# A change to a kernel

A Trainium2 kernel in Tile. Each change is traced through the code before it is run; then its result is given, and at the end why.

## The inputs

The reference program's inputs, by name, type and shape:

~~~text
L0_attn_x: float32 [4, 1024, 128]
L0_attn_W_in: float32 [128, 512]
L0_attn_conv_w: float32 [256, 4]
L0_attn_conv_b: float32 [256]
L0_attn_W_xproj: float32 [256, 40]
L0_attn_W_dt: float32 [8, 256]
L0_attn_b_dt: float32 [256]
L0_attn_A_log: float32 [256, 16]
L0_attn_D: float32 [256]
L0_attn_W_out: float32 [256, 128]
L0_ffn_wg: float32 [128, 8]
L0_ffn_w1: float32 [8, 128, 512]
L0_ffn_b1: float32 [8, 512]
L0_ffn_w2: float32 [8, 512, 128]
L0_ffn_b2: float32 [8, 128]
L1_attn_Wq: float32 [128, 128]
L1_attn_Wk: float32 [128, 128]
L1_attn_Wv: float32 [128, 128]
L1_attn_Wo: float32 [128, 128]
L1_attn_Wf1: float32 [128, 8]
L1_attn_Wf2: float32 [8, 128]
L1_attn_Wg1: float32 [128, 8]
L1_attn_Wg2: float32 [8, 128]
L1_attn_norm_weight: float32 [128]
L1_ffn_phi_w: float32 [2048, 128]
L1_ffn_phi_b: float32 [2048]
L1_ffn_expert_w: float32 [64, 128, 128]
L1_ffn_expert_b: float32 [64, 128]
~~~

## The kernel

This version passes the check below. Parts that the changes do not touch are left out, as marked.

~~~python
from contextlib import ExitStack
from types import SimpleNamespace
import concourse.bass as bass
import concourse.tile as tile
from concourse import mybir
from concourse._compat import with_exitstack
from concourse.masks import make_identity, make_upper_triangular
F32 = mybir.dt.float32
I32 = mybir.dt.int32
BF16 = mybir.dt.bfloat16
AF = mybir.ActivationFunctionType
ALU = mybir.AluOpType
AX = mybir.AxisListType
PSUM = bass.MemoryType.PSUM
DRAM = bass.MemoryType.DRAM
P = 128
B, S, D = 4, 1024, 128
T = B * S
NT = T // P
EPS = 1e-5
E, K, H, CAP = 8, 2, 512, 1024
NHC = H // P
NSLOT = E * CAP
NSB = NSLOT // P
DI, DS, DC, DR = 256, 16, 4, 8
# ... lines 26 to 31 stand in the diff
NH, HD = 16, 8
GO = 32
ENGINES = {
    mybir.EngineType.PE, mybir.EngineType.DVE, mybir.EngineType.Activation,
    mybir.EngineType.Pool,
}
COLS = {}
_n = 0
for _name, _w in (
    ("b1", E * NHC),
    ("conv_b", NC),
    ("b_dt", NC),
    ("D", NC),
    ("A_log", NC * DS),
    ("norm_w", 1),
):
    COLS[_name] = slice(_n, _n + _w)
    _n += _w
NCOLS = _n
@with_exitstack
def macaron_kernel(ctx: ExitStack, tc: tile.TileContext, a: dict, out: bass.AP):
    nc = tc.nc
    const = ctx.enter_context(tc.tile_pool(name="const", bufs=1))
    small = ctx.enter_context(tc.tile_pool(name="small", bufs=2))
    dram = ctx.enter_context(tc.tile_pool(name="dram", bufs=1, space=DRAM))
    x = const.tile([P, NT, D], F32, name="x")
    x_in = a["x"].rearrange("b (j p) d -> p (b j) d", p=P)
    for j in range(0, NT, 4):
        nc.sync.dma_start(out=x[:, j : j + 4, :], in_=x_in[:, j : j + 4, :])
    def load(name, shape, pool=const, eng=nc.scalar):
        t = pool.tile(shape, F32, name=name, tag=name)
        eng.dma_start(out=t, in_=a[name])
        return t
    cols = load("cols", [P, NCOLS])
    wg = load("wg", [D, E])
# ... lines 67 to 81 left out
    def ln_begin(tag):
        return (
            const.tile([P, NT, 2], F32, name=f"mv{tag}"),
            const.tile([P, NT], F32, name=f"rstd{tag}"),
            const.tile([P, NT], F32, name=f"nmr{tag}"),
# ... lines 87 to 95 left out
        )
    def ln_stats(ln, j0, n=4):
        ln_sums(ln, j0, n)
        ln_eps(ln, j0, n)
    def ln_pow(ln, j0, n=4):
        js = slice(j0, j0 + n)
        nc.gpsimd.tensor_tensor(
            ln[1][:, js], ln[1][:, js], half_t.to_broadcast([P, n]), ALU.pow
        )
    def ln_minus(ln, j0, n=4):
        mv, rstd, nmr = ln
        js = slice(j0, j0 + n)
        nc.vector.scalar_tensor_tensor(
            nmr[:, js], mv[:, js, 0], -1.0, rstd[:, js], ALU.mult, ALU.mult
        )
    def ln_root(ln, j0, n=4):
        ln_pow(ln, j0, n)
        ln_minus(ln, j0, n)
    def ln_group(ln, j0):
        ln_stats(ln, j0)
        ln_root(ln, j0)
    def ln_stats_act(ln, j0, n=4):
        mv, rstd, nmr = ln
        js = slice(j0, j0 + n)
        junk = small.tile([P, D], F32, name="junk")
# ... lines 121 to 126 stand in the diff
            )
        nc.scalar.activation(
            rstd[:, js], mv[:, js, 1], AF.Identity, bias=eps_t, scale=1.0 / D
        )
    def ln_root_pool(ln, j0, n=4):
        _, rstd, nmr = ln
        js = slice(j0, j0 + n)
        nc.gpsimd.tensor_tensor(
            rstd[:, js], rstd[:, js], half_t.to_broadcast([P, n]), ALU.pow
        )
        nc.gpsimd.tensor_tensor(nmr[:, js], nmr[:, js], rstd[:, js], ALU.mult)
    def ln_pieces(ln, j):
        yield
        ln_sums(ln, j, 2)
        yield
        ln_sums(ln, j + 2, 2)
        ln_eps(ln, j)
        yield
        ln_pow(ln, j)
        yield
        yield
        ln_minus(ln, j)
        yield
        yield
        yield
# ... lines 152 to 156 left out
    def moe_routes(tag, tp):
        xn_d = dram.tile([T, D], F32, name=f"xn_d{tag}")
# ... lines 159 to 172 left out
        rev = iota("rev", [P, E], [[-1, E]], base=E)
        p1 = iota("p1", [P, 1], [[0, 1]], base=1, mult=1)
        spare = iota("spare", [P, NSB], [[P, NSB]], base=K * T + 1, mult=1)
        keep = tp.tile([P, E, K * NT], F32, name="keep")
        nc.gpsimd.memset(keep, 1.0)
        nc.gpsimd.memset(keep[:, :, 0:1], 0.0)
        mask = tp.tile([P, E, 1 + K * NT], BF16, name="mask")
        nc.gpsimd.iota(
            mask[:, :, 0:1], [[CAP // P, E], [0, 1]], base=0, channel_multiplier=0,
            allow_small_or_imprecise_dtypes=True,
        )
        m = tp.tile([P, K, NT], F32, name="m")
        t1 = tp.tile([P, NT], F32, name="t1")
        end = tp.tile([P, K, NT], F32, name="end")
        sc = tp.tile([P, NT, E], F32, name="sc")
        eq = tp.tile([P, NT, E], F32, name="eq")
        xn_v = xn_d.rearrange("(j p) d -> p j d", p=P)
        lgs = tp.tile([P, NT, E], F32, name="lgs")
        def tiles(j, ln, eng, xp, ps, tag=None):
            xn = xp.tile([P, 4, D], F32, name="xr")
            for i in range(4):
                ln_apply(xn[:, i, :], j + i, ln)
            yield
            pt = ps.tile([P, 4, P], F32, name="pt", tag=tag or "pt")
            for i in range(4):
                nc.tensor.transpose(pt[:, i, :], xn[:, i, :], ident)
            yield
            eng.dma_start(out=xn_v[:, j : j + 4, :], in_=xn)
# ... lines 201 to 212 stand in the diff
            bc = [P, w, E]
            rev_b = rev.unsqueeze(1).to_broadcast(bc)
            s_, q_ = lg, eq[:, js, :]
            for k in range(K):
                o = 1 + k * NT + js.start
                mk = mask[:, :, o : o + w].rearrange("p e j -> p j e")
                nc.vector.tensor_reduce(m[:, k, js], s_, AX.X, ALU.max)
                nc.vector.tensor_tensor(
                    q_, s_, m[:, k, js].unsqueeze(2).to_broadcast(bc), ALU.is_equal
                )
                nc.vector.tensor_tensor(q_, q_, rev_b, ALU.mult)
                nc.vector.tensor_reduce(t1[:, js], q_, AX.X, ALU.max)
                t1_b = t1[:, js].unsqueeze(2).to_broadcast(bc)
                nc.vector.tensor_tensor(mk, rev_b, t1_b, ALU.is_equal)
                if k + 1 < K:
                    nc.vector.scalar_tensor_tensor(
                        sc[:, js, :], mk, -1e30, s_, ALU.mult, ALU.add
                    )
                    s_ = sc[:, js, :]
                nc.vector.tensor_scalar(
                    end[:, k, js], t1[:, js], -float(CAP), float((E + 1) * CAP),
                    ALU.mult, ALU.add,
                )
        def slots(src, dest, gate):
            with ExitStack() as s1:
                sp = s1.enter_context(tc.tile_pool(name=f"rslot{tag}", bufs=1))
                wk = s1.enter_context(tc.tile_pool(name=f"rwork{tag}", bufs=4))
                ps1 = s1.enter_context(tc.tile_pool(name=f"rps1{tag}", bufs=1, space=PSUM))
                colp = ps1.tile([P, P], F32, name="colp")
                nc.scalar.copy(colp, col)
                C = K * NT
                tot = ps1.tile([P, E * C], F32, name="tot")
                nc.tensor.matmul(tot, ones, mask[:, :, 0:C], start=True, stop=True)
                pre = ps1.tile([P, E * C], F32, name="pre")
                nc.tensor.matmul(pre, tri, mask[:, :, 1:], start=True, stop=True)
                pos = sp.tile([P, E * C], F32, name="pos")
# ... lines 249 to 252 left out
                pos3 = pos.rearrange("p (e c) -> p e c", e=E)
                nc.vector.tensor_tensor(pos3, pos3, mask[:, :, 1:], ALU.mult)
                slot = sp.tile([P, C], F32, name="slot")
                nc.vector.tensor_reduce(
                    slot, pos.rearrange("p (e c) -> p c e", e=E), AX.X, ALU.add
# ... lines 258 to 287 left out
                        hv[:, :, 0, :], hi, col[:, cs].unsqueeze(2).to_broadcast(hb), ALU.mult
                    )
                    nc.scalar.activation(hv[:, :, 1, :], hi, AF.Copy, scale=p1)
                    for i in range(W):
                        nc.tensor.matmul(
                            inv, lo[:, i, :], hv[:, i, :, :],
                            start=(c0 + i == 0), stop=(c0 + i == C - 1),
                        )
                none = sp.tile([P, NSB], F32, name="none")
                nc.vector.tensor_scalar(none, inv[:, 1, :], 0.0, None, ALU.is_equal)
                nc.vector.tensor_tensor(none, none, spare, ALU.mult)
                row = sp.tile([P, NSB], F32, name="row")
                nc.scalar.copy(row, inv[:, 1, :])
                nc.vector.scalar_tensor_tensor(
                    row, inv[:, 0, :], float(P), row, ALU.mult, ALU.add
                )
                nc.vector.scalar_tensor_tensor(dest, row, -1.0, none, ALU.add, ALU.add)
                nc.vector.tensor_scalar(src, dest, T - 1, None, ALU.bitwise_and)
                d = sp.tile([P, NT], F32, name="d")
                nc.gpsimd.tensor_tensor(d, m[:, 1, :], m[:, 0, :], ALU.subtract)
                nc.scalar.activation(d, d, AF.Exp)
                g1 = sp.tile([P, NT], F32, name="g1")
                nc.gpsimd.tensor_scalar(g1, d, 1.0, 2.0, ALU.add, ALU.mult)
                nc.vector.reciprocal(gate[:, 0, :], g1)
                nc.vector.tensor_tensor(gate[:, 1, :], gate[:, 0, :], d, ALU.mult)
# ... lines 313 to 319 stand in the diff
            wk = s1.enter_context(tc.tile_pool(name=f"ework{tag}", bufs=3))
            ps = s1.enter_context(tc.tile_pool(name=f"eps{tag}", bufs=2, space=PSUM))
            psh = s1.enter_context(tc.tile_pool(name=f"epsh{tag}", bufs=4, space=PSUM))
            NBLK = NSB // 4
            gs, dTs, hTs, eos = {}, {}, {}, {}
            spacer = wk.tile([P, 1], F32, name="spacer")
            def gather(c):
                gs[c] = gp.tile([P, D], F32, name="g")
                nc.gpsimd.indirect_dma_start(
                    out=gs[c], out_offset=None, in_=xn_d,
                    in_offset=bass.IndirectOffsetOnAxis(ap=src[:, c : c + 1], axis=0),
                )
            def scatter(c):
                d = nc.gpsimd.indirect_dma_start(
                    out=y2_d,
                    out_offset=bass.IndirectOffsetOnAxis(ap=dest[:, c : c + 1], axis=0),
                    in_=eos[c // 4][:, c % 4, :], in_offset=None,
                )
                tc.declare_no_dep(d.ins, group=f"rows{tag}", reason="rows of their own")
                tc.add_to_no_dep_group(f"rows{tag}", d.ins)
            def turn(blk):
                pt = ps.tile([P, 4, P], F32, name="pt")
                for i in range(4):
                    nc.tensor.transpose(pt[:, i, :], gs.pop(blk * 4 + i), ident)
                dTs[blk] = wk.tile([P, 4 * P], F32, name="dT")
                nc.vector.tensor_copy(dTs[blk], pt.rearrange("p i q -> p (i q)"))
            def hidden(blk):
                e = blk * 4 * P // CAP
                dT = dTs.pop(blk)
# ... lines 349 to 358 left out
            def output(blk):
                e = blk * 4 * P // CAP
                hT = hTs.pop(blk)
                po = ps.tile([P, 4, D], F32, name="po")
# ... lines 363 to 394 left out
    def combine(gate, ln, n=2, tag=None):
        y_v = y2_d[: K * T, :].rearrange("(k j p) d -> p k j d", k=K, p=P)
        ys = {}
        def bring(j, yp):
            if j < NT:
# ... lines 400 to 440 left out
    def mamba_layer(ln, ln_next, first, route, rxp):
        HB = 512
        NJ = HB // P
        bc_d = dram.tile([B, 2, 2, DS, HB], F32, name="bc_d")
        with ExitStack() as s:
            wp = s.enter_context(tc.tile_pool(name="mw", bufs=1))
            xp = s.enter_context(tc.tile_pool(name="mx", bufs=2))
            bp = s.enter_context(tc.tile_pool(name="mb", bufs=2))
            tp = s.enter_context(tc.tile_pool(name="mtmp", bufs=2))
            wk = s.enter_context(tc.tile_pool(name="mwork", bufs=4))
            ps = s.enter_context(tc.tile_pool(name="mps", bufs=1, space=PSUM))
            psb = s.enter_context(tc.tile_pool(name="mpsb", bufs=1, space=PSUM))
# ... lines 453 to 455 left out
            w_x = load("w_x", [P, NC, XO[2] + DS], wp)
# ... lines 457 to 459 left out
            nc.scalar.dma_start(
                out=cw.rearrange("p k c -> p (k c)"), in_=a["conv_wT"].partition_broadcast(P)
            )
            for k in range(DC):
                nc.vector.tensor_tensor(cw[:, k, :], cw[:, k, :], w_in[:, :DI], ALU.mult)
            def col(name, c):
                i = COLS[name].start + c
                return cols[:, i : i + 1]
            A = wp.tile([P, NC * DS], F32, name="A")
            nc.scalar.activation(A, cols[:, COLS["A_log"]], AF.Exp)
            nc.vector.tensor_scalar(A, A, -1.0, None, ALU.mult)
            dg = wp.tile([P, NC, P], F32, name="dg")
            for c in range(NC):
                nc.vector.tensor_scalar(dg[:, c, :], ident, col("D", c), None, ALU.mult)
            xTs = [wp.tile([P, DC - 1 + S], F32, name=f"xT{i}") for i in range(2)]
            for t in xTs:
                nc.gpsimd.memset(t[:, 0 : DC - 1], 0.0)
            def prologue(b, h, r, ps=ps, tag="mm"):
                r.update(b=b, h=h)
                xT = xTs[b % 2]
                o = DC - 1 + h * HB
                xns = []
                for i in range(NJ):
                    g = b * (S // P) + h * NJ + i
                    xn = wk.tile([P, D], F32, name="xn")
# ... lines 485 to 496 stand in the diff
                pu = None
                for q in range(2 * NC + 1):
                    old, c = pu, q % NC
                    if q > 0:
                        if q <= NC:
                            nc.scalar.activation(
                                uc[:, q - 1, :], old, AF.Identity, bias=col("conv_b", q - 1)
                            )
                        else:
                            nc.scalar.copy(zs[:, q - 1 - NC, :], old)
                    if q < 2 * NC:
                        pu = ps.tile([P, HB], F32, name="pu", tag=tag)
                    if q < NC:
                        for k in range(DC):
                            nc.tensor.matmul(
                                pu, cw[:, k, c * P : (c + 1) * P],
                                xT[:, k + h * HB : k + h * HB + HB],
                                start=(k == 0), stop=(k == DC - 1),
                            )
                    elif q < 2 * NC:
                        nc.tensor.matmul(
                            pu, w_in[:, q * P : (q + 1) * P], xT[:, o : o + HB],
                            start=True, stop=True,
                        )
# ... lines 521 to 524 left out
                dbc = r["dbc"] = bp.tile([XO[2] + DS, HB], F32, name="dbc")
                pp = ps.tile([P, HB], F32, name="pp", tag=tag)
                for c in range(NC):
                    nc.tensor.matmul(
                        pp[: XO[2] + DS, :], w_x[:, c, :], uc[:, c, :],
# ... lines 530 to 532 left out
                nc.scalar.copy(dbc, pp[: XO[2] + DS, :])
                for i in range(2):
                    nc.sync.dma_start(
                        out=bc_d[b, h, i], in_=dbc[XO[1 + i] : XO[1 + i] + DS, :]
# ... lines 537 to 542 left out
                for c in range(NC + 1):
# ... lines 544 to 549 left out
                        )
                    if c < NC:
                        pd = ps.tile([P, HB], F32, name="pd", tag=tag)
                        nc.tensor.matmul(
                            pd, w_dt[:, c * P : (c + 1) * P], dbc[:DR, :],
                            start=True, stop=True,
                        )
                    yield
                nc.scalar.activation(e, e, AF.Exp, scale=-1.0)
                w = tp.tile([P, HB, NC], F32, name="w")
                nc.scalar.activation(w, e, AF.Identity, bias=one_t)
                yield
                l = tp.tile([P, HB, NC], F32, name="l")
                nc.scalar.activation(l, w, AF.Ln)
                yield
                nc.vector.scalar_tensor_tensor(w, w, -1.0, e, ALU.add, ALU.subtract)
                nc.vector.tensor_tensor(l, l, w, ALU.subtract)
                yield
                nc.vector.tensor_tensor(delta, delta, l, ALU.add)
                nc.vector.tensor_tensor(
                    du, delta, uc.rearrange("p c t -> p t c"), ALU.mult
                )
                r.update(zs=zs, uc=uc, delta=delta, du=du)
                yield
            one_t = wp.tile([P, 1], F32, name="one_t")
# ... lines 575 to 580 stand in the diff
                    r["C", n // NG] = wk.tile([P, NG, HB], F32, name="Cs", bufs=3)
                    nc.sync.dma_start(
# ... lines 583 to 589 stand in the diff
                    )
                else:
                    r["B", n] = psb.tile([P, HB], F32, name="pb")
                    o = XO[1]
                    nc.tensor.matmul(
                        r["B", n],
                        ident[o : o + DS, o + n : o + n + 1].to_broadcast([DS, P]),
# ... lines 597 to 603 stand in the diff
                    ALU.mult,
                )
            def decay(r, n):
                for c in range(NC):
                    dA = r["dA", n, c] = psa.tile([P, HB], F32, name="dA")
                    nc.scalar.activation(
                        dA, r["delta"][:, :, c], AF.Exp,
                        scale=A[:, c * DS + n : c * DS + n + 1],
                    )
            def scan(r, n):
                b, h = r["b"], r["h"]
                dBu = r.pop(("dBu", n))
                hst = r["h", n] = wk.tile([P, HB, NC], F32, name="hst")
                for c in range(NC):
                    nc.vector.tensor_tensor_scan(
                        hst[:, :, c], r.pop(("dA", n, c)), dBu[:, :, c],
                        0.0 if h == 0 else carry[b][:, c, n : n + 1],
                        ALU.mult, ALU.add,
                    )
            def keep(r, n):
                b = r["b"]
                if r["h"] == 0:
                    if n == 0:
                        carry[b] = xp.tile([P, NC, DS], F32, name="carry")
                    nc.scalar.copy(carry[b][:, :, n], r["h", n][:, HB - 1, :])
# ... lines 629 to 635 stand in the diff
                if n == 0:
                    r["py"] = psy.tile([P, NC, HB], F32, name="py")
                    for c in range(NC):
                        nc.tensor.matmul(
                            r["py"][:, c, :], dg[:, c, :], r["uc"][:, c, :],
                            start=True, stop=False,
                        )
                hc = r.pop(("hc", n))
                for c in range(NC):
                    nc.tensor.matmul(
                        r["py"][:, c, :], ident, hc[:, :, c], start=False, stop=(n == DS - 1)
                    )
            def epilogue(r):
                zs = r["zs"]
                nc.vector.tensor_tensor(zs, zs, r["py"], ALU.mult)
                yield
                yield
                po = ps.tile([P, NJ, D], F32, name="po", tag="mm")
                for i in range(NJ):
                    for c in range(NC):
                        nc.tensor.matmul(
                            po[:, i, :], zs[:, c, i * P : (i + 1) * P], w_out[:, c, :],
                            start=(c == 0), stop=(c == NC - 1),
                        )
                yield
                jj = r["b"] * (S // P) + r["h"] * NJ
                nc.vector.tensor_tensor(
# ... lines 663 to 672 stand in the diff
            rs = [{} for _ in halves]
            units = [(i, n) for i in range(len(halves)) for n in range(DS)]
            def at(f, k):
                if 0 <= k < len(units):
                    f(rs[units[k][0]], units[k][1])
            with tc.manual_schedule(engines=ENGINES):
                bring, pieces = first
                for j in range(0, 16, 4):
                    bring(j, wk)
                run(pieces(0, wk))
                others = (_ for j in range(4, NT, 4) for _ in pieces(j, wk))
                for _ in prologue(*halves[0], rs[0], psa, "dA"):
                    for _ in range(3):
                        next(others, None)
                run(others)
                for k in range(3):
                    at(fetch, k)
                at(feed, 0)
                at(feed, 1)
                at(decay, 0)
                at(decay, 1)
                LEAD = 5
                ahead, old, behind = (iter(()) for _ in range(3))
                for k in range(-LEAD, len(units) + 7):
                    if k % DS == DS - LEAD and (k + LEAD) // DS + 1 < len(rs):
                        i = (k + LEAD) // DS + 1
                        old, ahead = ahead, prologue(*halves[i], rs[i])
                    if k < 0:
                        next(ahead, None)
# ... lines 702 to 719 stand in the diff
    def soft_weights(pool):
        phiN = load("phiT", [D, NS], pool)
        pbc = pool.tile([P, NSC], F32, name="pbc")
        flag = pool.tile([1, 1], I32, name="flag")
        with (
            tc.tile_pool(name="fold", bufs=2) as wk,
            tc.tile_pool(name="foldp", bufs=2, space=PSUM) as ps,
        ):
            pb = wk.tile([NSC, P], F32, name="pb", bufs=1)
            nc.scalar.dma_start(out=pb, in_=a["phib"].rearrange("(c p) -> c p", p=P))
            ones = wk.tile([P, P], F32, name="ones", bufs=1)
            nc.gpsimd.memset(ones, 1.0)
            n2 = wk.tile([P, NS // 512], F32, name="n2", bufs=1)
            for q in range(NS // 512):
                qs = slice(q * 512, (q + 1) * 512)
                sq = wk.tile([P, 512], F32, name="sq")
                nc.scalar.activation(sq, phiN[:, qs], AF.Square)
                pn = ps.tile([P, 512], F32, name="pn")
                nc.tensor.matmul(pn, ones, sq, start=True, stop=True)
                nc.vector.tensor_reduce(n2[:, q : q + 1], pn, AX.X, ALU.max)
                pr = ps.tile([P, 512], F32, name="pr")
                nc.tensor.matmul(
                    pr, ident[:, D - 1 : D].to_broadcast([P, P]), phiN[:, qs],
                    start=True, stop=True,
                )
                nc.vector.tensor_tensor(phiN[:, qs], pr, phiN[:, qs], ALU.subtract)
            pt = ps.tile([P, 512], F32, name="pt", tag="pn")
            nc.tensor.transpose(pt[:, :NSC], pb, ident[:NSC, :NSC])
            nc.scalar.copy(pbc, pt[:, :NSC])
# ... lines 749 to 753 left out
            pc = ps.tile([P, 512], F32, name="pc", tag="pr")
# ... lines 755 to 760 left out
            nc.scalar.activation(pb, pb, AF.Copy, scale=-1.0)
            pb_d = dram.tile([1, NS], F32, name="pb_d")
            nc.sync.dma_start(out=pb_d.rearrange("o (c p) -> (o c) p", p=P), in_=pb)
# ... lines 764 to 782 left out
    def soft_bounded(phiN, phiM, pbc, ew, eb, tag, ln, first=None, rest=None, after=None, last=False, yp=None):
# ... lines 784 to 786 left out
        NK = 2 * NT
# ... lines 788 to 791 left out
        with ExitStack() as s:
            sp = s.enter_context(tc.tile_pool(name=f"soft{tag}", bufs=1))
# ... lines 794 to 797 left out
            wk = s.enter_context(tc.tile_pool(name=f"swk{tag}", bufs=4))
            psl = s.enter_context(tc.tile_pool(name=f"spl{tag}", bufs=2, space=PSUM))
            psm = s.enter_context(tc.tile_pool(name=f"spm{tag}", bufs=4, space=PSUM))
            xT = sp.tile([P, T], F32, name="xT")
            nc.gpsimd.memset(xT[96:P, :], 1.0)
            yt = sp.tile([P, NSC, D], F32, name="yt")
            nmh = sp.tile([P, NT, 2], F32, name="nmh")
            nm = sp.tile([P, NT], F32, name="nm")
# ... lines 806 to 819 left out
            def take(g):
                nc.scalar.copy(
                    xT[: D - 1, g * TB : (g + 1) * TB], pts.pop(g)[: D - 1, :TB]
                )
            def logits(k):
                j, hf = divmod(k, 2)
                l = ls[k] = psl.tile([P, HS], F32, name="l", tag="l")
                for q in range(2):
                    o = hf * HS + q * 512
                    nc.tensor.matmul(
                        l[:, q * 512 : (q + 1) * 512], xT[:, j * P : (j + 1) * P],
                        phiN[:, o : o + 512], start=True, stop=True,
                    )
                nc.vector.tensor_reduce(nmh[:, j, hf : hf + 1], l, AX.X, ALU.min)
            def expo(k):
                j, hf = divmod(k, 2)
                exs[k] = ep.tile([P, NG, PS], F32, name="ex", tag="e")
                nc.scalar.activation(
                    exs[k].rearrange("p n s -> p (n s)"), ls.pop(k), AF.Exp,
# ... lines 839 to 844 left out
            def weigh(k):
                dms[k] = dp.tile([P, NG, PS], F32, name="dm", tag="d")
                nc.gpsimd.tensor_tensor(
                    dms[k], exs.pop(k), sms.pop(k).unsqueeze(2).to_broadcast([P, NG, PS]),
                    ALU.mult,
                )
            def spread(k):
                j, hf = divmod(k, 2)
                dmf = dms.pop(k).rearrange("p n s -> p (n s)")
                for q in range(2):
                    if j == 0:
                        px[hf * 2 + q] = psm.tile([P, 512], F32, name="px", tag="m")
                    nc.tensor.matmul(
                        px[hf * 2 + q], xns[j // 4][:, j % 4, :],
                        dmf[:, q * 512 : (q + 1) * 512],
                        start=(j == 0), stop=(j == NT - 1),
                    )
            def maxima(j0, n):
# ... lines 863 to 866 left out
                mr = wk.tile([NT, P], F32, name="mr", bufs=2)
                nc.scalar.copy(mr[:n, :], pt[:n, :P])
# ... lines 869 to 872 left out
                nc.sync.dma_start(out=xT[D - 1 : D, ts], in_=nm_d[:, ts])
            mids = [{} for _ in range(NQ)]
            def mid_a(q):
                r = mids[q]
                xs = ep.tile([P, 4, P], F32, name="xs", tag="e")
                nc.vector.tensor_scalar(
                    xs.rearrange("p i q -> p (i q)"), px.pop(q), -33000.0, 65000.0,
# ... lines 880 to 921 left out
            def clogits(u):
                t, c = divmod(u, CS)
                pl = pls[u] = psl.tile([P, 2, TB], F32, name="pl", tag="l")
                for i in range(2):
                    nc.tensor.matmul(
                        pl[:, i, :], phiM[:, (2 * c + i) * P : (2 * c + i + 1) * P],
                        xT[:, t * TB : (t + 1) * TB], start=True, stop=True,
                    )
            def cexpo(u):
                t, c = divmod(u, CS)
                pl = pls.pop(u)
# ... lines 933 to 947 left out
            def denom(t):
                pd = psm.tile([P, TB], F32, name="pd", tag="m")
                nc.tensor.matmul(
                    pd, smod.rearrange("p g s -> p (g s)"), accs.pop(t), start=True, stop=True
# ... lines 952 to 959 left out
            def mix(u):
                t, c = divmod(u, CS)
                if c == 0:
                    pys[t] = psm.tile([P, TB], F32, name="py", tag="m")
                L = Ls.pop(u)
# ... lines 965 to 969 left out
                if c == CS - 1:
                    yTs[t] = dp.tile([P, TB], F32, name="yT", tag="d")
                    nc.scalar.copy(yTs[t], pys.pop(t))
            def finish(t):
                po = psm.tile([P, 4, P], F32, name="po", tag="m")
                yT = yTs.pop(t)
# ... lines 976 to 986 left out
            with tc.manual_schedule(engines=ENGINES):
# ... lines 988 to 1000 left out
                others = (_ for j in range(8, NT, 4) for _ in pieces(j, yp))
                for k in range(NK + CS * NB + XL + 3):
                    next(others, None)
                    if k < NK:
                        logits(k)
                        expo(k)
                        g, r = divmod(k, 8)
                        if 4 * (g + 1) < NT:
# ... lines 1009 to 1013 left out
                        elif r == 4:
                            maxima(0, NT - 4)
                    u = k - NK
                    if u == 0:
                        maxima(NT - 4, 4)
# ... lines 1019 to 1040 left out
    def soft_layer(phiT, ew, eb, tag, ln, after=None, last=False):
        with ExitStack() as s:
            sp = s.enter_context(tc.tile_pool(name=f"soft{tag}", bufs=1))
            xT = sp.tile([P, T], F32, name="xT")
            nc.gpsimd.memset(xT[96:P, :], 1.0)
            yt = sp.tile([P, NSC, D], F32, name="yt")
            mp = sp.tile([P, NT, PS], F32, name="mp")
            smod = group_sum(sp)
            with ExitStack() as s1:
                mid = s1.enter_context(tc.tile_pool(name=f"smid{tag}", bufs=1))
                xs = mid.tile([P, NS], F32, name="xs")
                with ExitStack() as s2:
                    d1 = s2.enter_context(tc.tile_pool(name=f"sd{tag}", bufs=3))
                    xnp = s2.enter_context(tc.tile_pool(name=f"sxn{tag}", bufs=3))
                    psx = s2.enter_context(
                        tc.tile_pool(name=f"spsx{tag}", bufs=1, space=PSUM)
                    )
                    ps = s2.enter_context(
                        tc.tile_pool(name=f"sps{tag}", bufs=2, space=PSUM)
# ... lines 1060 to 1064 left out
                    for j0 in range(0, NT, 4):
                        xn = xnp.tile([P, 4, D], F32, name="xn")
                        pt = ps.tile([P, HS], F32, name="pt", tag="l")
# ... lines 1068 to 1073 left out
                        nc.scalar.copy(
                            xT[: D - 1, j0 * P : (j0 + 4) * P], pt[: D - 1, : 4 * P]
                        )
                        for i in range(4):
                            j = j0 + i
                            mh = d1.tile([P, 2, PS], F32, name="mh")
                            for hf in range(2):
                                l = ps.tile([P, HS], F32, name="l", tag="l")
                                for q in range(2):
                                    o = hf * HS + q * 512
                                    nc.tensor.matmul(
                                        l[:, q * 512 : (q + 1) * 512],
                                        xT[:, j * P : (j + 1) * P],
# ... lines 1087 to 1114 left out
                                for q in range(2):
                                    o = hf * HS + q * 512
                                    nc.tensor.matmul(
                                        px[:, o : o + 512], xn[:, i, :],
                                        dmf[:, q * 512 : (q + 1) * 512],
                                        start=(j == 0), stop=(j == NT - 1),
# ... lines 1121 to 1129 left out
                ps = s1.enter_context(tc.tile_pool(name=f"smps{tag}", bufs=2, space=PSUM))
                xt = mid.tile([P, NSC, D], F32, name="xt")
                smv = mid.tile([P, NSC, 2], F32, name="smv")
                for c in range(0, NSC, 4):
                    pt = ps.tile([P, 4, P], F32, name="pt")
# ... lines 1135 to 1138 left out
                    nc.scalar.copy(xt[:, c : c + 4, :], pt)
# ... lines 1140 to 1146 left out
                for c in range(0, NSC, 4):
                    pt = ps.tile([P, 4, P], F32, name="pt")
# ... lines 1149 to 1159 left out
                    pe = ps.tile([P, 4, D], F32, name="pe")
# ... lines 1161 to 1170 left out
            with ExitStack() as s1:
                lp = s1.enter_context(tc.tile_pool(name=f"sl{tag}", bufs=2))
                wk = s1.enter_context(tc.tile_pool(name=f"swk{tag}", bufs=2))
# ... lines 1174 to 1178 left out
                def logits(t):
                    ts = slice(t * TB, (t + 1) * TB)
                    mr = wk.tile([P, 4, 4, PS], F32, name="mr")
                    nc.vector.tensor_copy(
                        mr, mp[:, t * 4 : t * 4 + 4, :].unsqueeze(2).to_broadcast([P, 4, 4, PS])
                    )
                    pm = psm.tile([P, TB], F32, name="pm", tag="m")
                    for i in range(4):
                        nc.tensor.matmul(
                            pm[:, i * P : (i + 1) * P],
                            mr[:, i, :, :].rearrange("p g s -> p (g s)"),
                            ident, start=True, stop=True,
                        )
                    mb = wk.tile([P, TB], F32, name="mb")
                    nc.scalar.copy(mb, pm)
                    L = lp.tile([P, NSC, TB], F32, name="L")
                    acc = wk.tile([P, 2, TB], F32, name="acc")
                    for c in range(0, NSC, 2):
                        pl = psl.tile([P, 2, TB], F32, name="pl")
                        for i in range(2):
                            nc.tensor.matmul(
                                pl[:, i, :], phiT[:, (c + i) * P : (c + i + 1) * P],
                                xT[:, ts], start=True, stop=True,
                            )
                        L2 = L[:, c : c + 2, :]
                        nc.vector.tensor_tensor(
                            L2, pl, mb.unsqueeze(1).to_broadcast([P, 2, TB]), ALU.subtract
                        )
                        nc.scalar.activation(L2, L2, AF.Exp)
                        if c == 2:
                            nc.gpsimd.tensor_tensor(acc, L[:, 0:2, :], L2, ALU.add)
                        elif c > 2:
                            nc.gpsimd.tensor_tensor(acc, acc, L2, ALU.add)
                    return L, acc
                def mix(t, L, acc):
# ... lines 1214 to 1221 left out
                    py = psy.tile([P, TB], F32, name="py")
# ... lines 1223 to 1233 left out
                    nc.scalar.copy(yT, py)
# ... lines 1235 to 1245 left out
                held = logits(0)
                for t in range(T // TB):
                    ahead = logits(t + 1) if t + 1 < T // TB else None
                    mix(t, *held)
                    held = ahead
    def gla_layer(ln, ln_next):
        with ExitStack() as s:
            wp = s.enter_context(tc.tile_pool(name="gw", bufs=1))
            bp = s.enter_context(tc.tile_pool(name="gb", bufs=2))
            wk = s.enter_context(tc.tile_pool(name="gwork", bufs=2))
            ps = s.enter_context(tc.tile_pool(name="gps", bufs=2, space=PSUM))
# ... lines 1257 to 1284 left out
            ph = ps.tile([P, 4, P], F32, name="ph", tag="mm")
# ... lines 1286 to 1289 left out
            nc.scalar.copy(spread_w, ph[:, :2, :])
# ... lines 1291 to 1298 left out
            ph = ps.tile([P, 4, P], F32, name="ph", tag="mm")
# ... lines 1300 to 1304 left out
            nc.scalar.copy(hback, ph)
            nw = cols[:, COLS["norm_w"]]
            HB = 512
            NJ = HB // P
            NV = 2
            steps = [(p, i) for p in range(2) for i in range(0, HD // 2, NV)]
            halves = [(b, h) for b in range(B) for h in range(2)]
            NU = len(steps)
            rs = [{} for _ in halves]
            sts, qss, pvs = {}, {}, {}
            def prologue(u):
                r = rs[u]
                j0 = u * NJ
                pt = ps.tile([P, NJ, P], F32, name="pt", tag="mm")
                for i in range(NJ):
# ... lines 1320 to 1323 left out
                xT = bp.tile([P, HB], F32, name="xT")
                nc.scalar.copy(xT, pt.rearrange("p i q -> p (i q)"))
                yield
                qkv = r["qkv"] = bp.tile([P, 3, HB], F32, name="qkv")
                for i in range(2):
                    pq = ps.tile([P, HB], F32, name="pq", tag="mm")
                    nc.tensor.matmul(pq, wqkv[:, i, :], xT, start=True, stop=True)
                    nc.scalar.activation(qkv[:, i, :], pq, AF.Silu)
                yield
                pq = ps.tile([P, HB], F32, name="pq", tag="mm")
                nc.tensor.matmul(pq, wqkv[:, 2, :], xT, start=True, stop=True)
                nc.scalar.copy(qkv[:, 2, :], pq)
                p1 = ps.tile([P, HB], F32, name="p1", tag="mm")
                nc.tensor.matmul(p1[: GO + HD, :], wfg1, xT, start=True, stop=True)
                lr = bp.tile([GO + HD, HB], F32, name="lr")
                nc.scalar.copy(lr, p1[: GO + HD, :])
                yield
                fg = r["fg"] = bp.tile([P, 2, HB], F32, name="fg", bufs=3)
                for i, o in enumerate((0, GO)):
                    p2 = ps.tile([P, HB], F32, name="p2", tag="mm")
# ... lines 1344 to 1363 left out
            def scan(k):
                r = rs[k // NU]
                kv = pvs.pop(k)
# ... lines 1367 to 1380 left out
            def sums(k):
# ... lines 1382 to 1385 left out
                qs = qss.pop(k)
# ... lines 1387 to 1392 left out
            def epilogue(u):
# ... lines 1394 to 1400 left out
                pm = ps.tile([P, P], F32, name="pm", tag="mm")
# ... lines 1402 to 1410 left out
                pr = ps.tile([P, HB], F32, name="pr", tag="mm")
# ... lines 1412 to 1417 left out
                py = ps.tile([P, NJ, D], F32, name="py", tag="mm")
                for i in range(NJ):
# ... lines 1420 to 1423 left out
                nc.vector.tensor_tensor(
                    x[:, u * NJ : (u + 1) * NJ, :], x[:, u * NJ : (u + 1) * NJ, :], py, ALU.add
                )
                if u < 2:
                    ln_stats(ln_next, u * NJ)
                yield
            NK = NU * len(halves)
            with tc.manual_schedule(engines=ENGINES):
# ... lines 1432 to 1435 left out
                ahead, behind = iter(()), iter(())
                for k in range(NK + 6):
# ... lines 1438 to 1448 left out
                    next(ahead, None)
                    if k >= NU + 2 and k % NU == 2:
                        behind = epilogue(k // NU - 1)
                    next(behind, None)
    def moe_weights(pool):
        w1 = load("w1", [D, E, H], pool, nc.sync)
        w2 = load("w2", [P, E, NHC, D], pool, nc.sync)
        b2 = pool.tile([P, E, D], F32, name="b2")
        nc.sync.dma_start(
            out=b2.rearrange("p e d -> p (e d)"), in_=a["b2"].partition_broadcast(P)
        )
        return w1, w2, b2
    lns = [ln_begin(i) for i in range(6)]
    gates = [const.tile([P, K, NT], F32, name=f"gate{i}") for i in range(2)]
    src = const.tile([P, NSB], I32, name="src")
    dest = const.tile([P, NSB], I32, name="dest")
    for j in range(0, NT, 4):
        ln_group(lns[0], j)
    with tc.tile_pool(name="moewa", bufs=1) as wpool:
        weights = moe_weights(wpool)
        with tc.tile_pool(name="rtmpa", bufs=1) as tp:
            route = moe_routes("a", tp)
            with (
                tc.tile_pool(name="rxa", bufs=4) as xp,
                tc.tile_pool(name="rpsa", bufs=2, space=PSUM) as ps,
# ... lines 1474 to 1479 stand in the diff
        moe_experts(*weights, "a", route.xn_d, src, dest)
    spool = ctx.enter_context(tc.tile_pool(name="softw", bufs=1, side="right"))
    phiN, pbc, flag = soft_weights(spool)
    with tc.tile_pool(name="rtmpb", bufs=1, side="right") as tp:
        route = moe_routes("b", tp)
        with tc.tile_pool(name="rxb", bufs=1) as rxp:
            mamba_layer(lns[1], lns[2], combine(gates[0], lns[1], 4, "hst"), route, rxp)
        wpool = ctx.enter_context(ExitStack())
        weights = moe_weights(wpool.enter_context(tc.tile_pool(name="moewb", bufs=1)))
        route.slots(src, dest, gates[1])
    spool2 = ctx.enter_context(tc.tile_pool(name="softw2", bufs=1, side="right"))
    ew, eb = expert_weights(spool2)
    phiM = spool2.tile([D, NS], F32, name="phiM")
    nc.scalar.copy(phiM, phiN)
    mone = spool2.tile([1, 512], F32, name="mone")
    nc.vector.memset(mone, -1.0)
    nc.sync.dma_start(
        out=phiM[D - 1 : D, :].rearrange("o (r c) -> o r c", c=512),
        in_=mone.unsqueeze(1).to_broadcast([1, NS // 512, 512]),
    )
    moe_experts(*weights, "b", route.xn_d, src, dest)
    wpool.close()
    def behind_soft(soft):
        gla_layer(lns[4], lns[5])
        ln_root(lns[5], 0, 8)
# ... lines 1505 to 1508 left out
    with tc.If(bounded > 0) as cmp:
        def soft(*a_, **k_):
            soft_bounded(phiN, phiM, pbc, ew, eb, *a_, **k_)
        with tc.tile_pool(name="yb", bufs=2) as yp:
            soft("a", lns[3], combine(gates[1], lns[3]), after=after, yp=yp)
        behind_soft(soft)
    with cmp.Else():
        def soft(*a_, **k_):
            rest = k_.pop("rest", None)
            if rest:
                for j in range(8, NT, 4):
# ... lines 1520 to 1522 left out
        with tc.tile_pool(name="yc", bufs=2) as yp:
# ... lines 1524 to 1526 left out
            for j in range(0, NT, 4):
# ... lines 1528 to 1530 left out
def kernel(**inputs):
    import numpy as np
    import concourse.bacc as bacc
    from concourse.bass_utils import run_bass_kernel_spmd
# ... lines 1535 to 1555 left out
    w_x = np.zeros((DI, XO[2] + DS), np.float32)
    for o, f, n in ((XO[0], 0, DR), (XO[1], DR, DS), (XO[2], DR + DS, DS)):
        w_x[:, o : o + n] = i["L0_attn_W_xproj"][:, f : f + n]
    arrays = {
# ... lines 1560 to 1563 left out
        "w2": i["L0_ffn_w2"].reshape(E, NHC, P, D).transpose(2, 0, 1, 3),
# ... lines 1565 to 1589 left out
    out = nc.dram_tensor("out", (B, S, D), F32, kind="ExternalOutput").ap()
# ... lines 1591 to 1594 left out
~~~

## The check

Each version is built for the chip and then run in the instruction-level simulator with its race detector on. The run must end, and the outputs must be finite and agree with the reference within bounds. A version can fail by a data race, a semaphore race, a deadlock, NaN or inf, wrong values, a read of memory that it has not written, or a refusal by the build. The simulator fills memory that was never written with NaN and refuses most reads of bytes that still belong to an earlier tile. Tile gives a tile its slot at its first write; tiles of one tag take their slots in the order in which the code first writes them, while other ready work may be reordered; a deadlock over slots is found when the kernel is built.

## Change 1, to the kernel above

~~~diff
--- before.py
+++ after.py
@@ -26,6 +26,7 @@
 NC = DI // P
 XO = (0, 32, 64)
 POOL_STATES = frozenset(n for n in range(DS) if n * 6 % DS >= 6)
+LAST_STATES = frozenset(n for n in range(DS) if n * 10 % DS >= 10)
 NE, PS = 64, 32
 NS = NE * PS
 NSC = NS // P
@@ -121,6 +122,7 @@
         for j in range(j0, j0 + n):
             nc.scalar.activation(junk, x[:, j, :], AF.Copy, accum_out=mv[:, j, 0:1])
         nc.scalar.activation(nmr[:, js], mv[:, js, 0], AF.Copy, scale=-1.0 / D)
+        yield
         for j in range(j0, j0 + n):
             nc.scalar.activation(
                 junk, x[:, j, :], AF.Square, bias=nmr[:, j : j + 1], accum_out=mv[:, j, 1:2]
@@ -201,12 +203,14 @@
             xT = xp.tile([P, 4, P], F32, name="xrT")
             nc.scalar.copy(xT, pt)
             yield
-            lg = ps.tile([P, 4, E], F32, name="lg", tag=tag or "lg")
+            late.append((j, xT))
+        late = []
+        def logits(ps, tag):
+            j, xT = late.pop()
+            lg = ps.tile([P, 4, E], F32, name="lg", tag=tag)
             for i in range(4):
                 nc.tensor.matmul(lg[:, i, :], xT[:, i, :], wg, start=True, stop=True)
-            yield
-            nc.scalar.copy(lgs[:, j : j + 4, :], lg)
-            yield
+            return lambda: nc.scalar.copy(lgs[:, j : j + 4, :], lg)
         def top_two(j0, w):
             js = slice(j0, j0 + w)
             lg = lgs[:, js, :]
@@ -313,7 +317,9 @@
                 nc.vector.tensor_scalar(full, full, -1.0, 1.0, ALU.mult, ALU.add)
                 gate_f = gate.rearrange("p k j -> p (k j)")
                 nc.vector.tensor_tensor(gate_f, gate_f, full, ALU.mult)
-        return SimpleNamespace(xn_d=xn_d, tiles=tiles, top_two=top_two, slots=slots)
+        return SimpleNamespace(
+            xn_d=xn_d, tiles=tiles, logits=logits, top_two=top_two, slots=slots
+        )
     def moe_experts(w1, w2, b2, tag, xn_d, src, dest):
         with ExitStack() as s1:
             gp = s1.enter_context(tc.tile_pool(name=f"gath{tag}", bufs=20))
@@ -485,12 +491,12 @@
                     ln_apply(xn, g, ln)
                     xns.append(xn)
                 yield
-                yield
                 pt = ps.tile([P, NJ, P], F32, name="pt", tag=tag)
                 for i in range(NJ):
                     nc.tensor.transpose(pt[:, i, :], xns[i], ident)
                 yield
                 nc.scalar.copy(xT[:, o : o + HB], pt.rearrange("p i q -> p (i q)"))
+                yield
                 yield
                 zs = bp.tile([P, NC, HB], F32, name="zs", bufs=3)
                 uc = bp.tile([P, NC, HB], F32, name="uc")
@@ -575,6 +581,10 @@
             nc.gpsimd.memset(one_t, 1.0)
             NG = 4
             carry = {}
+            def is_last(r):
+                return r["b"] == B - 1 and r["h"] == 1
+            def by_pool(r, n):
+                return n in (LAST_STATES if is_last(r) else POOL_STATES)
             def fetch(r, n):
                 b, h = r["b"], r["h"]
                 if n % NG == 0:
@@ -583,7 +593,7 @@
                         out=r["C", n // NG],
                         in_=bc_d[b, h, 1, n : n + NG].partition_broadcast(P),
                     )
-                if n in POOL_STATES:
+                if by_pool(r, n):
                     r["B", n] = wk.tile([P, HB], F32, name="Bs")
                     nc.sync.dma_start(
                         out=r["B", n], in_=bc_d[b, h, 0, n].partition_broadcast(P)
@@ -597,7 +607,7 @@
                         r["dbc"][o : o + DS, :], start=True, stop=True,
                     )
             def feed(r, n):
-                eng = nc.gpsimd if n in POOL_STATES else nc.vector
+                eng = nc.gpsimd if by_pool(r, n) else nc.vector
                 dBu = r["dBu", n] = wk.tile([P, HB, NC], F32, name="dBu")
                 eng.tensor_tensor(
                     dBu, r["du"], r.pop(("B", n)).unsqueeze(2).to_broadcast([P, HB, NC]),
@@ -629,7 +639,8 @@
             def times_c(r, n):
                 hc = r["hc", n] = wk.tile([P, HB, NC], F32, name="hc", bufs=3)
                 Cs = r["C", n // NG][:, n % NG, :]
-                nc.gpsimd.tensor_tensor(
+                eng = nc.vector if is_last(r) and n == DS - 1 else nc.gpsimd
+                eng.tensor_tensor(
                     hc, r.pop(("h", n)), Cs.unsqueeze(2).to_broadcast([P, HB, NC]), ALU.mult
                 )
             def sums(r, n):
@@ -663,10 +674,13 @@
                     x[:, jj : jj + NJ, :], x[:, jj : jj + NJ, :], po, ALU.add
                 )
                 yield
-                ln_stats_act(ln_next, jj, NJ)
-                yield
+                if is_last(r):
+                    ln_stats(ln_next, jj, NJ)
+                else:
+                    yield from ln_stats_act(ln_next, jj, NJ)
+                yield
+                yield "late"
                 ln_root_pool(ln_next, jj, NJ)
-                yield
                 yield
                 yield from route.tiles(jj, ln_next, nc.sync, rxp, ps, "mm")
             halves = [(b, h) for b in range(B) for h in range(2)]
@@ -702,18 +716,27 @@
                         continue
                     if k > DS and k % DS == 2:
                         behind = epilogue(rs[k // DS - 1])
+                    if k == len(units) + 2:
+                        route.top_two(0, NT - NJ)
                     at(fetch, k + 3)
+                    copy = None
+                    if k > DS and k % DS == DS - 1:
+                        copy = route.logits(psb, "pb")
                     at(scan, k)
-                    next(behind, None)
+                    late = next(behind, None)
                     at(keep, k)
                     at(decay, k + 2)
                     at(times_c, k - 1)
                     at(feed, k + 2)
                     at(sums, k - 2)
+                    if late:
+                        next(behind)
                     next(old, None)
                     next(ahead, None)
-                route.top_two(0, NT - NJ)
+                    if copy:
+                        copy()
                 run(behind)
+                route.logits(psb, "pb")()
                 route.top_two(NT - NJ, NJ)
     MAX_B = 8.0
     MAX_N2 = 2.0
@@ -1474,6 +1497,7 @@
             ):
                 for j in range(0, NT, 4):
                     run(route.tiles(j, lns[0], nc.scalar, xp, ps))
+                    route.logits(ps, "lg")()
                     if j % 8 == 4:
                         route.top_two(j - 4, 8)
             route.slots(src, dest, gates[0])
~~~

### Trace

1. Hunks in order.
- `LAST_STATES`: a second set of state indices.
- `ln_stats_act` becomes a generator with one `yield`. It touches `junk`, `mv`, `nmr`, `rstd`.
- `tiles` ends at `late.append((j, xT))`. The new `logits(ps, tag)` pops it, writes PSUM tile `lg` and returns the copy into `lgs`.
- `SimpleNamespace` gains `logits`.
- `prologue`: one `yield` moves from before the transposes to after the `xT` copy.
- `is_last`, `by_pool`: used in `fetch` (`Bs` in SBUF or `pb` in PSUM) and in `feed` (engine).
- `times_c`: the last unit goes to VectorE.
- `epilogue`: the last half uses `ln_stats`, the others the generator. `yield "late"` is added and one `yield` is dropped after `ln_root_pool`.
- Main loop: `top_two` at k = 130, `logits(psb, "pb")` at k % 16 = 15, an extra `next(behind)`, `copy()` last.
- First MoE: `route.logits(ps, "lg")()` after each `run`.

2. `late` in `moe_routes` is a list and in the mamba loop a local; they sit in different functions. In the first MoE, `run(route.tiles(...))` exhausts the generator, so one entry is appended and then popped, for j = 0, 4, ..., 28. The copy into `lgs` is issued before `top_two(j - 4, 8)`. This hunk holds.

3. Is `late` filled before each pop in mamba? For half 0, `epilogue` is made at k = 18. The calls are: k=18 `zs` product; 19 nothing; 20 `po`; 21 add to `x`; 22 sums; 23 squares; 24 returns `"late"`, and the extra `next` issues `ln_root_pool`. Then 25 `ln_apply`, 26 transposes, 27 DMA and `xT` copy, 28 append. The pop comes at k=31. The extra `next(behind)` has no default, but the `yield` after `ln_root_pool` catches it. Half 3 shifts by 48: append 76, pop 79. Half 6: epilogue at 114, append 124, pop 127. `top_two(0, 28)` at k=130 follows all seven copies (31, 47, ..., 127). Half 7 starts at 130, runs out in `run(behind)`, and is popped after it. The counts agree.

4. Tag `"mm"` has one slot. The epilogue's `po` stays at phases 4 and 5 (k mod 16), and the route transposes stay at 10 with their copy at 11, because the extra call makes up for the added yield. The prologue's `pt` moves from phase 13 to 12, with its copy at 13. Phase 12 formerly held `lg` under `mm`, which now lives in `psb`. So `pt` finds the slot drained by the phase 11 copy. The prologue's later segments start where they did, since the number of yields is unchanged. Lines 521–549 are partly left out, but their phase did not move.

5. Tag `"pb"` has one slot. Names act as tags here: `xTs` has two tiles named `xT0` and `xT1` in a one-buffer pool. Does `lg` collide with an unread `pb`? At k=31 `fetch(34)` has n=2, and 2·6 % 16 = 12, so it goes to `Bs`. The previous `pb` (unit 32) was fed at k=30. At k=111 `fetch(114)` belongs to half 7: 2·10 % 16 = 4, not in `LAST_STATES`, so TensorE writes `pb`. `lg` then needs the slot that only `feed(114)`, at k=112 on VectorE, frees.

6. Is that a cycle? TensorE stops at the logits of k=111, and ScalarE stops at `copy()` at the end of k=111. VectorE before `feed(114)` has `scan(111)` and `scan(112)`. Their `dA` come from `decay` at k=109 and 110, both ahead of `copy()`. `keep(111)` also precedes `copy()` on ScalarE. The `pb` matmul of unit 114 precedes the blocked one on TensorE. `du` of half 7 was already needed by `feed(112)` at k=110. `dBu` needs `scan(110)` only. So `feed(114)` runs and all queues move: a stall, no deadlock.

7. `LAST_STATES` is {1, 3, 6, 9, 11, 14}, leaving neighbours such as 4,5 and 7,8 and 12,13 on `pb`. Fetch of n=5 at k=114 waits for `feed(116)`, issued on VectorE later in k=114. Ahead of it stand `scan(114)` and the `zs` product, whose `py` was closed by `sums(111)` at k=113. For n=8 at k=117 VectorE has the add of `po`, whose matmuls were issued at k=116. For n=13 at k=122 VectorE needs nothing issued later on TensorE. No cycle shows. `fetch` and `feed` use the same predicate, so GpSimd always reads `Bs` in SBUF and never PSUM; the Trainium skill's PSUM page bars GpSimd from it.

8. `times_c(127)` on VectorE reads SBUF `hst` and `Cs` and writes SBUF `hc`. It is legal, and Tile adds the waits. It is issued at k=128, after `scan(127)`.

9. The last half's statistics. Who writes `nmr` before `ln_root_pool` reads it? For halves 0 to 6, `ln_stats_act` issues `nc.scalar.activation(nmr[:, js], mv[:, js, 0], AF.Copy, scale=-1.0 / D)`, so `nmr` holds minus the mean. Then `nc.gpsimd.tensor_tensor(nmr[:, js], nmr[:, js], rstd[:, js], ALU.mult)` multiplies it in place.

10. For half 7, b=3 and h=1, so jj = 24 + 4 = 28 and js = 28:32. At k=134 (fifth call) `is_last(r)` is true and `ln_stats(ln_next, 28, 4)` runs: `ln_sums` then `ln_eps`. On that route the printed partner is `ln_root`, that is `ln_pow` then `ln_minus`, and `ln_minus` forms `nmr` from `mv[:, js, 0]` times -1.0 times `rstd`, never reading `nmr`. The new branch never reaches `ln_minus`. `run(behind)` then executes `ln_root_pool(ln_next, 28, 4)`.

11. Could `ln_sums` or `ln_eps` write `nmr`? Their bodies (lines 87–95) are left out. The printed users show `ln_sums` filling `mv` and `ln_eps` filling `rstd`, while `ln_minus` builds `nmr` afresh, which would make an earlier write pointless. `ln_next` is `lns[2]`, whose `nmr2` is its own tile in `const`, with no memset in `ln_begin`'s printed lines. No printed line writes columns 28:32 before the read; before the change `ln_stats_act` did for half 7. GpSimd therefore reads never-written bytes as an operand. They hold the NaN fill, which would go through `ln_apply` into `xn_d` and the logits of tokens in tiles 28 to 31.

12. Weighing. The counts, the `mm` slot and the `pb` slot hold; the stall at k=111 resolves. The fault expected on every schedule is the read of `nmr[:, 28:32]` in `ln_root_pool` after `ln_stats`. The read itself comes first, its NaN second. The remaining doubt is the left-out bodies of `ln_sums` and `ln_eps`, and whether the fault is reported as the read or as the NaN. The forecast is a failure by a read of unwritten memory.

Verdict before the run: it reads memory that it has not written, or goes out of bounds (chance of passing: 8 in 100).

### Result

The version read memory that it had not written, or went out of bounds.

~~~text
RuntimeError: Attempt to read data for sbuf tensor nmr2_97 (id: 21) accessed memory that's uninitialized
~~~

## Trying a fix

Steps 9 to 11 found this fault. The message's `nmr2` is the `nmr` tile of `lns[2]`; 97 and id 21 are only tile and tensor numbers. The message names no columns; 28:32 come from step 10. The last half needs the root that belongs to `ln_stats`, so `ln_root` builds `nmr` from `mv` and `rstd`.

~~~diff
--- before.py
+++ after.py
@@ -681,5 +681,8 @@
                 yield
                 yield "late"
-                ln_root_pool(ln_next, jj, NJ)
+                if is_last(r):
+                    ln_root(ln_next, jj, NJ)
+                else:
+                    ln_root_pool(ln_next, jj, NJ)
                 yield
                 yield from route.tiles(jj, ln_next, nc.sync, rxp, ps, "mm")
~~~

For half 7 `ln_minus` now writes `nmr[:, 28:32]` before `ln_apply` reads it, and halves 0 to 6 keep their path. The yields and slots do not change. VectorE gains one wait on GpSimd's power, issued before it in `run(behind)`, so no cycle arises. The left-out `ln_sums` likely stores mean and variance, as the other `ln_root` users require. A second fault hidden by the first remains the main risk. Chance of passing: 90 in 100.

The patched version passed the check.

The pass bears out that `ln_root` supplies what half 7 lacked, and the check found no second fault behind the first; the patched version was not run on a chip. It cures the fault. For the last half the product forming `nmr` moves from GpSimd to VectorE. Writing minus the mean to `nmr` after `ln_stats` would also do. The forecast's mean and variance in `mv` rested on left-out `ln_sums`; the pass agrees.

## Why change 1 failed

The rule comes from the message and the stated check: bytes must be written before they are read. Before the change every half went through `ln_stats_act`, whose copy with scale -1.0 / D filled `nmr` before the product in place. A chip would be harmed too (not run), because the code never puts minus the mean there, and whatever the bytes held would enter the normalisation of tiles 28 to 31.

The trace in hindsight. The forecast was right, and steps 9 to 11 decided it. Step 11 rested on left-out bodies when it said that `ln_sums` fills `mv` and `ln_eps` fills `rstd`; the failure supports that neither fills `nmr` for half 7, and the pass of the patched version agrees with what step 11 takes each of them to fill, though their lines are not printed. The first run also settles the doubt in step 12: the read is reported, not the NaN. The patched version keeps the `pb` and `mm` schedule and passed, so the finding of steps 4 to 7, no slot deadlock, stands for the build and the simulator.

To carry over. When a change swaps one helper of a two-part computation for a special case, list everything that the second helper reads, operands updated in place included, and check that the new first helper or some other earlier write fills it with the value expected, here minus the mean in `nmr` for `ln_root_pool`.
